# A change to a kernel

A Trainium2 kernel in raw Bass. Each change is traced through the code before it is run; then its result is given, and at the end why.

## The inputs

From the reference program:

~~~python
kernel_name = 'mk_conv_attn_hybrid_d4_conv_nchw512_r2_e3ce12'
~~~

The reference program's inputs, by name, type and shape:

~~~text
x: float32 [4, 256, 32, 32]
L0_conv_g_w: float32 [1, 256]
L0_conv_g_b: float32 [1]
L0_conv_theta_w: float32 [1, 256]
L0_conv_theta_b: float32 [1]
L0_conv_phi_w: float32 [1, 256]
L0_conv_phi_b: float32 [1]
L0_conv_w_w: float32 [256, 1]
L0_conv_w_b: float32 [256]
L0_conv_bn_gamma: float32 [256]
L0_conv_bn_beta: float32 [256]
L0_conv_bn_mean: float32 [256]
L0_conv_bn_var: float32 [256]
L0_conv_fc1_w: float32 [32, 256]
L0_conv_fc2_w: float32 [256, 32]
L1_conv_Wq: float32 [256, 256]
L1_conv_Wkv: float32 [512, 256]
L1_conv_Wo: float32 [256, 256]
L1_conv_bo: float32 [256]
L2_attn_ip_w: float32 [256, 256]
L2_attn_ip_b: float32 [256]
L2_attn_fw_ln_g: float32 [2, 256]
L2_attn_fw_ln_b: float32 [2, 256]
L2_attn_fw_slow_w: float32 [2, 776, 256]
L2_attn_fw_out_w: float32 [2, 256, 256]
L2_attn_ff_ln_g: float32 [256]
L2_attn_ff_ln_b: float32 [256]
L2_attn_ff_w1: float32 [1024, 256]
L2_attn_ff_b1: float32 [1024]
L2_attn_ff_w2: float32 [256, 1024]
L2_attn_ff_b2: float32 [256]
L2_ffn_input_patterns: float32 [1024, 256]
L2_ffn_process_input_weights: float32 [512, 1024]
L2_ffn_process_values: float32 [512, 128]
L2_ffn_output_input_weights: float32 [1024, 128]
L2_ffn_output_patterns: float32 [1024, 256]
L3_attn_w_qkv: float32 [256, 768]
L3_attn_conv_w: float32 [8, 8]
L3_attn_conv_b: float32 [8]
L3_attn_bn_gamma: float32 [8]
L3_attn_bn_beta: float32 [8]
L3_attn_w_out: float32 [256, 256]
L3_attn_b_out: float32 [256]
L3_ffn_w1: float32 [8, 256, 512]
L3_ffn_b1: float32 [8, 512]
L3_ffn_w2: float32 [8, 512, 256]
L3_ffn_b2: float32 [8, 256]
L3_ffn_wg: float32 [256, 8]
L3_ffn_bg: float32 [8]
~~~

## The kernel

This version passes the check below. Parts that the changes do not touch are left out, as marked.

~~~python
from contextlib import ExitStack
import concourse.bass as bass
from concourse import mybir
ALU = mybir.AluOpType
ACT = mybir.ActivationFunctionType
AX = mybir.AxisListType
F32 = mybir.dt.float32
P = 128
B, C, HW = 4, 256, 1024
T = B * HW
CH = C // P
GROUP = 512
NG = T // GROUP
TILE = 128
NT = T // TILE
HEADS, DH = 8, 32
# ... lines 17 to 28 left out
    def mark(self, ins):
        ins.then_inc(self.sem, 1)
        self.n += 1
    def sync(self):
        self.eng.wait_ge(self.sem, self.n)
    def done(self, ins):
        ins.then_inc(self.sem, 1)
        self.n += 1
        self.eng.wait_ge(self.sem, self.n)
# ... lines 38 to 42 left out
class Core:
# ... lines 44 to 51 left out
        self.bank = [self.psum[:, i, :] for i in range(8)]
    def sb(self, name, shape, ctx=None):
        return (ctx or self.ctx).enter_context(self.nc.sbuf_tensor(name, shape, F32))
# ... lines 55 to 58 left out
    def credit(eng, sem, n):
        eng.sem_inc(sem, n)
# ... lines 61 to 64 left out
    def const(self, name, lo=0, hi=P):
        return self.K[lo:hi, CONST[name], :]
# ... lines 67 to 72 left out
def load_stage(k):
    nc, d = k.nc, k.d
    s = k.sem("s_loaded")
    with nc.Block() as block:
        @block.sync
        def _(sp):
            sp.dma_start(k.K[:, :, :], d["const"]).then_inc(s, 16)
# ... lines 80 to 85 left out
def conv_stage(k):
# ... lines 87 to 89 left out
    with ExitStack() as ctx:
        sb = lambda n, s: k.sb(n, s, ctx)
# ... lines 92 to 100 left out
        inv = sb("c_inv", [P, 4, CH])
# ... lines 102 to 119 left out
        s_w, s_map, s_th, s_pool, s_fc1, s_hid, s_fc2, s_exp, s_gst, s_gavg, s_gvar, s_gsd, s_pg, s_img = (
            k.sem("s_c_" + n) for n in "w map th pool fc1 hid fc2 exp gst gavg gvar gsd pg img".split())
        s_var, s_std, s_vps, s_vm, s_ops, s_om, s_dch = (
            k.sem("s_c_" + n) for n in "var std vps vm ops om dch".split())
        bank = k.bank
        with nc.Block() as block:
# ... lines 126 to 134 left out
            def _(pe):
# ... lines 136 to 159 left out
                for src, w, sig, base, ready in ((pg, wv, s_vps, 0, None), (vm, wo, s_ops, 4, s_vm)):
                    if ready is not None:
                        pe.wait_ge(ready, 4)
                    for o in range(CH):
                        for n in range(2):
# ... lines 165 to 169 left out
                            mm.then_inc(sig, 1)
            @block.scalar
            def _(act):
                act.wait_ge(s_w, 96)
                act.wait_ge(s_var, 1)
                act.activation(inv[:, 1, :], inv[:, 0, :], ACT.Sqrt).then_inc(s_std, 1)
                with act.Fori(0, B) as b:
# ... lines 177 to 186 left out
                    act.activation(gate[:, 0, :], bank[7][:, 0:CH], ACT.Exp, scale=-1.0).then_inc(s_exp, 1)
                    act.wait_ge(s_gvar, b + 1)
                    act.activation(gv[:, 2, :], gv[:, 1, :], ACT.Sqrt).then_inc(s_gsd, 1)
                for sig, ready, dst, base in ((s_vm, s_vps, vm, 0), (s_om, s_ops, om, 4)):
                    for o in range(CH):
                        for n in range(2):
                            act.wait_ge(ready, 2 * o + n + 1)
                            act.activation(dst[:, o, 2 * n:2 * n + 2, :].rearrange("p b w -> p (b w)"),
                                           bank[base + 2 * o + n][:, 0:2 * W * W], ACT.Copy).then_inc(sig, 1)
            @block.vector
            def _(dve):
# ... lines 198 to 200 left out
                dve.tensor_scalar(inv[:, 0, :], vec("bn_var"), EPS, None, ALU.add).then_inc(s_var, 1)
# ... lines 202 to 210 left out
                with dve.Fori(0, B) as b:
# ... lines 212 to 224 left out
                    dve.tensor_tensor(pooled[:, :], pooled[:, :], inv[:, 3, :], ALU.add).then_inc(s_pool, 1)
# ... lines 226 to 273 left out
def norm_stage(k, name, src, dst, gain=None, shift=None):
    nc = k.nc
    HALF = NG // 2
    with ExitStack() as ctx:
# ... lines 278 to 282 left out
        s_zero, s_eps, s_mean, s_cen, s_sq, s_msq, s_std, s_rstd, s_bc, s_out, s_shift = (
            k.sem(f"s_{name}_{n}") for n in "zero eps mean cen sq msq std rstd bc out shift".split())
        bank = k.bank
        at = lambda ap, g: ap[:, :, GROUP * g:GROUP * g + GROUP]
        both = lambda ap: ap.unsqueeze(1).broadcast_to([P, CH, GROUP])
        with nc.Block() as block:
            @block.gpsimd
            def _(pool):
                pool.memset(eps[:, :], EPS)
                pool.memset(pick[:, :], 0.0).then_inc(s_zero, 1)
                pool.wait_ge(s_zero, 1)
                pool.memset(pick[:, HALF - 1:HALF], 1.0 / C).then_inc(s_eps, 1)
            @block.tensor
            def _(pe):
# ... lines 297 to 311 left out
                def spread(g):
                    pe.wait_ge(s_rstd, g // HALF + 1)
                    if g >= 3:
                        pe.wait_ge(s_out, g - 2)
                    r = g % HALF
                    pe.matmul(bank[5 + g % 3], k.const("ident")[0:HALF, r:r + 1].broadcast_to([HALF, P]),
                              rstd[:, g // HALF, :], start=True, stop=True).then_inc(s_bc, 1)
# ... lines 319 to 332 left out
            def _(act):
                k.load_table(act, ACT.Sqrt)
                act.wait_ge(s_eps, 1)
                def square(g):
# ... lines 337 to 339 left out
                    act.activation(sq[:, g % 3, :, :], at(dst, g), ACT.Square).then_inc(s_sq, 1)
# ... lines 341 to 344 left out
                def move(g):
                    if shift is not None:
                        act.wait_ge(s_out, g + 1)
                        for h in range(CH):
                            to = at(dst, g)[:, h, :]
                            act.activation(to, to, ACT.Identity, bias=k.vec(shift, h)).then_inc(s_shift, 1)
# ... lines 351 to 361 left out
            def _(dve):
                def centre(g):
                    dve.wait_ge(s_mean, g + 1)
                    dve.tensor_tensor(at(dst, g), at(src, g), both(bank[g % 3]), ALU.subtract).then_inc(s_cen, 1)
# ... lines 366 to 368 left out
                def scale(g):
                    dve.wait_ge(s_bc, g + 1)
                    dve.wait_ge(s_cen, g + 1)
                    if gain is None:
                        dve.tensor_tensor(at(dst, g), at(dst, g), both(bank[5 + g % 3]), ALU.mult).then_inc(s_out, 1)
                    else:
                        for h in range(CH):
                            to = at(dst, g)[:, h, :]
# ... lines 377 to 390 left out
def dense_stage(k, name, w_dram, src, dst, bias=None, add=False):
    nc = k.nc
    with ExitStack() as ctx:
        w = k.sb(f"{name}_w", [P, CH, C], ctx)
        s_w, s_mm, s_out = (k.sem(f"s_{name}_{n}") for n in "w mm out".split())
        bank = k.bank
        with nc.Block() as block:
# ... lines 398 to 413 left out
            def _(dve):
                k.credit(dve, s_out, 4)
                with dve.Fori(0, NG // 2) as i:
                    for u in range(2):
                        for o in range(CH):
                            dve.wait_ge(s_mm, i * 4 + 2 * u + o + 1)
                            to = dst[:, o, bass.ds(i * 2 * GROUP + u * GROUP, GROUP)]
# ... lines 421 to 429 left out
def ffn_stage(k, H, Y):
# ... lines 431 to 433 left out
    with ExitStack() as ctx:
# ... lines 435 to 438 left out
        s_w, s_up, s_relu, s_down, s_out = (k.sem(f"s_ff_{n}") for n in "w up relu down out".split())
        bank = k.bank
        with nc.Block() as block:
# ... lines 442 to 476 left out
            def _(dve):
                k.credit(dve, s_out, 4)
                with dve.Fori(0, NG // 2) as i:
                    for u in range(2):
                        for o in range(CH):
                            dve.wait_ge(s_down, i * 4 + 2 * u + o + 1)
                            to = Y[:, o, bass.ds(i * 2 * GROUP + u * GROUP, GROUP)]
# ... lines 484 to 487 left out
def fast_weight_stage(k, layer, H):
    nc, d = k.nc, k.d
    n_ = f"fw{layer}"
    HG = 4
    QKN = 2 * C
    with ExitStack() as ctx:
        sb = lambda n, s: k.sb(f"{n_}_{n}", s, ctx)
        w = sb("w", [P, CH, 3 * C + HEADS])
        stage = sb("stage", [P, CH, TILE])
        mx = sb("mx", [P, 16]); sm = sb("sm", [P, 16]); rs = sb("rs", [P, 16])
        dif = sb("dif", [P, QKN]); ex = sb("ex", [P, QKN])
        q = sb("q", [P, C]); kk = sb("kk", [P, 4, C])
        eb = sb("eb", [P, 3, HEADS])
# ... lines 501 to 519 stand in the diff
        rows = lambda c: slice(32 * c, 32 * c + 32)
        flat = lambda ap: ap.rearrange("p h j -> p (h j)")
        def bodies(body, eng, start=None):
            for i in range(-1, 4):
                body(i, i % 4, i + 1 < NT, i >= 0, i >= 1, i >= 2)
            with eng.Fori(1, NT // 4 - 1) as j:
                if start:
# ... lines 527 to 533 left out
        def since(i, n):
            return not isinstance(i, int) or i >= n
        with nc.Block() as block:
# ... lines 537 to 539 left out
            @block.gpsimd
            def _(pool):
                off = k.const("off")[:, 0:DH].unsqueeze(1).broadcast_to([P, HEADS, DH])
                def body(i, a, nxt, ch, so, rc):
                    if nxt:
                        pool.wait_ge(s_proj, i + 2)
                        pool.tensor_copy(stage[:, :, :], H[:, :, bass.ds((i + 1) * TILE, TILE)]).then_inc(s_staged, 1)
# ... lines 547 to 556 stand in the diff
            @block.tensor
            def _(pe):
                def project(i):
                    pe.wait_ge(s_staged, i + 1)
                    for b, (lo, hi) in ((0, (0, QKN)), (1, (QKN, 3 * C + HEADS))):
                        for h in range(CH):
                            mm = pe.matmul(bank[b][:, 0:hi - lo], stage[:, h, :], w[:, h, lo:hi],
                                           start=(h == 0), stop=(h == CH - 1))
                    mm.then_inc(s_proj, 1)
                def turn(i, a):
                    pe.wait_ge(s_qk, i + 1)
                    if since(i, 2):
                        pe.wait_ge(s_ptc, i - 1)
                    for c in range(2):
                        to = slice(P * c, P * c + P)
                        pe.transpose(bank[3][:, P * c:P * c + P], q[:, to], k.const("ident"))
                        pe.transpose(bank[3][:, C + P * c:C + P * c + P], kk[:, a, to], k.const("ident"))
                        mm = pe.transpose(bank[4][:, to], rhs[:, a % 2, 1, to], k.const("ident"))
                    mm.then_inc(s_tr, 1)
                def gram(a, half, sig):
                    for g in range(2):
                        for c in range(4):
                            for jb in range(2):
                                j = 2 * half + jb
                                at = 96 * (2 * g + half)
# ... lines 582 to 597 stand in the diff
                    mm.then_inc(s_pt, 1)
                def through_state(a, c):
                    for g in range(2):
                        at = slice(P * g + 32 * c, P * g + 32 * c + 32)
                        mm = pe.matmul(bank[6][rows(c), P * g:P * g + P], pkt[:, a % 2, at], M[:, g, :],
                                       start=True, stop=True)
                    mm.then_inc(s_ra, 1)
                def with_state(a, c):
                    for g in range(2):
                        for j in range(4):
                            pe.matmul(bank[7][rows(j), P * g + 32 * c:P * g + 32 * c + 32], M[rows(j), g, rows(j)],
                                      tr[rows(j), a, 1, g, rows(c)], start=(c == 0 and g == 0), stop=False)
                    for g in range(2):
                        for j in range(4):
                            at = P * g + 32 * j
                            mm = pe.matmul(bank[6][rows(j), C + at:C + at + 32], kk[rows(c), a, at:at + 32],
                                           U[rows(c), at:at + 32], start=True, stop=True)
                    mm.then_inc(s_rm, 1)
                def inside(a):
                    for g in range(2):
                        for j in range(HG):
                            hd = HG * g + j
                            mm = pe.matmul(bank[7][rows(j), P * g:P * g + P], U[:, DH * hd:DH * hd + DH],
                                           intra[:, a, 4 * (hd % 2) + hd // 2, :], start=False, stop=(g == 1))
                    mm.then_inc(s_intra, 1)
# ... lines 623 to 642 stand in the diff
                        pe.sem_inc(s_go, 1)
                        with_state(ra, 0)
                    if ch:
# ... lines 646 to 662 stand in the diff
                        with_state(ra, 1)
                    if nxt:
# ... lines 665 to 708 stand in the diff
                        with_state(ra, 3)
                        pe.wait_ge(s_in, r + 1)
                        inside(ra)
                pe.wait_ge(s_w, 16)
                k.credit(pe, s_proj, 1)
                bodies(body, pe)
            @block.scalar
            def _(act):
                def spread(to, of, scale, sig):
                    for c in range(4):
                        last = act.activation(to[rows(c), :, rows(c)], of[rows(c), :, :], ACT.Copy, scale=scale)
                    last.then_inc(sig, 1)
# ... lines 721 to 733 stand in the diff
                        spread(intra[:, a], qm, 1.0, s_in)
                    if nxt:
                        act.wait_ge(s_dif, i + 2)
# ... lines 737 to 754 stand in the diff
                            act.wait_ge(s_rm, i * 4 - 8)
                        act.activation(tr[:, (a + 1) % 4, 0, :, :], bank[4][:, 0:C].rearrange("p (g t) -> p g t", g=2),
                                       ACT.Copy)
# ... lines 758 to 769 stand in the diff
            @block.vector
            def _(dve):
                own = Steps(dve, s_dch)
                groups = lambda ap: ap.rearrange("p (g e) -> p g e", e=DH)
# ... lines 774 to 780 stand in the diff
                    dve.tensor_tensor(groups(dif[:, :]), groups(bank[0][:, :]), wide(mx[:, :], 16),
                                      ALU.subtract).then_inc(s_dif, 1)
                def sums(i):
                    dve.wait_ge(s_exp, i + 1)
                    own.mark(dve.tensor_reduce(sm[:, :], groups(ex[:, :]), AX.X, ALU.add))
                    own.done(dve.tensor_scalar(eb[:, 1, :], eb[:, 0, :], 1.0, None, ALU.add))
                    own.mark(dve.reciprocal(rs[:, :], sm[:, :]))
                    own.done(dve.reciprocal(eb[:, 2, :], eb[:, 1, :]))
                def softmax(i, a):
                    u = a % 2
                    if since(i, 1):
                        dve.wait_ge(s_tr, i)
                    own.mark(dve.tensor_tensor(groups(q[:, :]), groups(ex[:, 0:C]), wide(rs[:, 0:HEADS], HEADS), ALU.mult))
                    own.mark(dve.tensor_tensor(groups(kk[:, a, :]), groups(ex[:, C:QKN]), wide(rs[:, HEADS:16], HEADS),
# ... lines 795 to 799 left out
                def lower(i):
# ... lines 801 to 810 left out
                    dve.sem_inc(s_bg, 1)
                    own.mark(dve.tensor_tensor(l8[:, :, :], bg[:, :, :], small(1, HEADS), ALU.mult))
                    own.done(dve.tensor_tensor(z1[:, :, :], small(2, HEADS), l8t[:, :, :], ALU.subtract))
                    dve.sem_inc(s_l8, 1)
                def causal(i):
                    if since(i, 1):
                        dve.wait_ge(s_in, i)
                    for b in range(2):
                        own.mark(dve.tensor_tensor(qm[:, 4 * b:4 * b + 4, :], four(b)[:, :, 1, :], small(3, 4), ALU.mult))
                    own.sync()
                    dve.sem_inc(s_qm, 1)
                def corrected(r, a, c):
                    dve.wait_ge(s_ra, r * 4 + c + 1)
                    dve.tensor_tensor(U[rows(c), :], pu[rows(c), a % 2, :], bank[6][rows(c), 0:C],
                                      ALU.subtract).then_inc(s_u, 1)
                def state(r, c):
# ... lines 827 to 850 stand in the diff
                    if rc:
                        if since(r, 1):
                            dve.wait_ge(s_m, r * 5)
                            dve.wait_ge(s_intra, r)
                        dve.tensor_scalar(M[:, :, :], M[:, :, :], keep[:, bass.ds(r, 1)], None,
# ... lines 856 to 875 stand in the diff
                        corrected(r, ra, 2)
                    if nxt:
                        sums(i + 1)
                    if rc:
                        state(r, 2)
                    if nxt:
                        softmax(i + 1, (a + 1) % 4)
# ... lines 883 to 890 stand in the diff
                        state(r, 3)
                own.mark(dve.memset(keep[:, :], 1.0))
                own.sync()
                own.mark(dve.memset(keep[:, 0:NT:TPI], 0.0))
                own.mark(dve.memset(M[:, :, :], 0.0))
                own.mark(dve.memset(bank[6][:, C:2 * C], 0.0))
# ... lines 897 to 908 left out
def fast_weight_layer(k, H):
    with ExitStack() as ctx:
        Y = k.sb("Y", [P, CH, T], ctx)
# ... lines 912 to 922 left out
def pattern_stage(k, H, unsure):
# ... lines 924 to 932 left out
    with ExitStack() as ctx:
        sb = lambda n, s: k.sb(f"pt_{n}", s, ctx)
# ... lines 935 to 947 left out
        first = sb("first", [P, 2, 6])
# ... lines 949 to 951 left out
        at = sb("at", [P, 2]); mine = sb("mine", [P, 2, 8]); best = sb("best", [P, 2, 8]); kth = sb("kth", [P, 2, 2])
# ... lines 953 to 958 left out
        bank, psum = k.bank, k.psum
        flat = lambda ap: ap.rearrange("p b n -> p (b n)")
# ... lines 961 to 978 left out
        with nc.Block() as block:
            @block.sync
            def _(sp):
# ... lines 982 to 985 left out
                for to, n in ((w_proc, "pt_proc"), (w_val, "pt_val"), (w_out, "pt_out")):
                    sp.dma_start(to[:, :, :], d[n]).then_inc(s_w, 16)
# ... lines 988 to 1028 left out
            def _(pe):
# ... lines 1030 to 1039 left out
                def turn(s, u, b, chunks):
                    j = s - 3
                    pe.wait_ge(s_k, n_kept(j, u))
                    for c in range(chunks):
                        mm = pe.transpose(bank[b + c // 4][:, P * (c % 4):P * (c % 4) + P],
                                          acts[:, lane(j), u, P * c:P * c + P], k.const("ident"))
                    mm.then_inc(s_t, 1)
# ... lines 1047 to 1077 left out
                def to_result(s):
# ... lines 1079 to 1085 left out
                    for u in range(2):
# ... lines 1087 to 1091 left out
                        mm.then_inc(s_y, 1)
# ... lines 1093 to 1106 left out
            def _(act):
# ... lines 1108 to 1115 left out
                def turned_copy(s, u):
                    act.wait_ge(s_t, n_turn(s, u))
                    kind = turned(s)
                    if kind == PROC:
                        act.activation(flat(keptT[:, u, 0:N_PROC // P, :]), bank[6 + u], ACT.Copy).then_inc(s_tc, 1)
                    else:
                        b = (2, 0)[u] if kind == IN else (2, 6)[u]
                        act.activation(flat(keptT[:, u, :, :]), flat(psum[:, b:b + 2, :]), ACT.Copy).then_inc(s_tc, 1)
# ... lines 1124 to 1146 left out
                def aggregated(s, u):
                    j = s - 3
                    act.wait_ge(s_ag, n_of_layer(j, u))
                    act.activation(agg[:, u, :], bank[2 + u][:, 0:TILE], ACT.Copy).then_inc(s_agc, 1)
                def result(s, u):
                    j = s - 3
                    act.wait_ge(s_y, n_of_layer(j, u))
                    n = tile(j, u)
                    act.activation(H[:, :, TILE * n:TILE * n + TILE],
                                   bank[2 + 4 * u][:, 0:CH * TILE].rearrange("p (h t) -> p h t", h=CH),
                                   ACT.Copy).then_inc(s_yc, 1)
# ... lines 1158 to 1284 left out
def search_stage(k, H):
# ... lines 1286 to 1289 left out
    with ExitStack() as ctx:
        sb = lambda n, s: k.sb(f"ps_{n}", s, ctx)
# ... lines 1292 to 1302 left out
        (s_w, s_staged, s_a, s_g, s_k, s_t, s_tc, s_p, s_gp, s_top, s_ex, s_kp, s_tp, s_tpc, s_ag, s_agc,
         s_o, s_go, s_ko, s_to, s_toc, s_y, s_x, s_dch) = (k.sem(f"s_ps_{n}") for n in (
             "w staged a g k t tc p gp top ex kp tp tpc ag agc o go ko to toc y x dch").split())
        bank, psum = k.bank, k.psum
        with nc.Block() as block:
            @block.sync
            def _(sp):
                for to, n in ((w_in, "pt_in"), (w_proc, "pt_proc"), (w_val, "pt_val"), (w_out, "pt_out")):
                    sp.dma_start(to[:, :, :], d[n]).then_inc(s_w, 16)
# ... lines 1312 to 1318 left out
            def _(pe):
                pe.wait_ge(s_w, 80)
                k.credit(pe, s_a, 1)
                with pe.Fori(0, NT) as i:
                    pe.wait_ge(s_staged, i + 1)
                    pe.wait_ge(s_go, i + 1)
# ... lines 1325 to 1333 left out
                    mm.then_inc(s_t, 1)
# ... lines 1335 to 1362 left out
                    mm.then_inc(s_y, 1)
            @block.scalar
            def _(act):
                flat = lambda ap: ap.rearrange("p b n -> p (b n)")
                k.credit(act, s_go, 1)
                with act.Fori(0, NT) as i:
                    act.wait_ge(s_a, i + 2)
                    act.activation(acts[:, :], flat(psum[:, 0:2, :]), ACT.Gelu).then_inc(s_g, 1)
                    act.wait_ge(s_t, i + 1)
                    act.activation(flat(keptT[:, :, :]), flat(psum[:, 2:4, :]), ACT.Copy).then_inc(s_tc, 1)
# ... lines 1373 to 1377 left out
                    act.activation(flat(keptT[:, 0:4, :]), bank[5], ACT.Copy).then_inc(s_tpc, 1)
                    act.wait_ge(s_ag, i + 1)
                    act.activation(agg[:, :], bank[6][:, 0:TILE], ACT.Copy).then_inc(s_agc, 1)
                    act.wait_ge(s_o, i + 1)
                    act.activation(acts[:, :], flat(psum[:, 0:2, :]), ACT.Gelu).then_inc(s_go, 1)
                    act.wait_ge(s_to, i + 1)
                    act.activation(flat(keptT[:, :, :]), flat(psum[:, 2:4, :]), ACT.Copy).then_inc(s_toc, 1)
            @block.vector
            def _(dve):
# ... lines 1387 to 1395 left out
                with dve.Fori(0, NT) as i:
# ... lines 1397 to 1410 left out
                    dve.wait_ge(s_go, i + 2)
# ... lines 1412 to 1414 left out
                    dve.wait_ge(s_y, i + 1)
# ... lines 1416 to 1419 left out
def head_mixing_stage(k, H):
# ... lines 1421 to 1428 left out
    with ExitStack() as ctx:
        sb = lambda n, s: k.sb(f"hm_{n}", s, ctx)
# ... lines 1431 to 1457 left out
        bank, psum = k.bank, k.psum
        flat2 = lambda ap: ap.rearrange("p b n -> p (b n)")
        with nc.Block() as block:
# ... lines 1461 to 1470 left out
            def _(pool):
# ... lines 1472 to 1477 left out
                def weights(b, i, u):
                    pool.wait_ge(s_rinv, b * TI + i + 1)
                    pool.tensor_tensor(mix[:, u, :], kron[:, :, :].rearrange("p g n -> p (g n)"),
                                       rinv[:, u:u + 1].broadcast_to([P, HEADS * QT_]), ALU.mult).then_inc(s_mix, 1)
# ... lines 1482 to 1498 left out
            def _(pe):
# ... lines 1500 to 1503 left out
                with pe.Fori(0, B) as b:
# ... lines 1505 to 1559 left out
                    def turn(i, u, free=True):
                        pe.wait_ge(s_cp, b * TI + i + 2)
                        if free:
                            pe.wait_ge(s_ac, b * TI + i)
                        for m in range(MT):
                            mm = pe.transpose(bank[6 + m // 4][:, P * (m % 4):P * (m % 4) + P],
                                              Aq[:, u, P * m:P * m + P], k.const("ident"))
                        mm.then_inc(s_t, 1)
# ... lines 1568 to 1610 left out
            def _(act):
                k.load_table(act, ACT.Exp)
                with act.Fori(0, B) as b:
# ... lines 1614 to 1621 left out
                    def keep(i, u, fresh=False):
                        act.wait_ge(s_aq, b * TI + i + 1)
                        if not fresh:
                            act.wait_ge(s_t, b * TI + i - 1)
                            act.wait_ge(s_run, b * TI + i)
                            act.wait_ge(s_sq, b * TI + i - 1)
                        act.activation(Aq[:, u, :], flat2(psum[:, 4:6, :]), ACT.Copy).then_inc(s_cp, 1)
                    for pr in range(NPAIR):
                        act.wait_ge(s_q, b * 8 + 2 * pr + 2)
                        act.activation(q[:, pr, 512:HW], bank[2 * pr + 1], ACT.Copy, scale=SCALE).then_inc(s_q_act, 1)
                    for pr in range(NPAIR):
                        act.wait_ge(s_k, b * 4 + pr + 1)
                        act.activation(kt[:, pr, :], bank[pr], ACT.Copy).then_inc(s_k_ev, 1)
# ... lines 1635 to 1658 left out
            def _(dve):
                own = Steps(dve, s_pch)
                dve.wait_ge(s_w, 112)
                dve.tensor_tensor(kron[:, :, :], k.const("mkron").rearrange("p (g n) -> p g n", g=HEADS),
                                  wcol[:, :].unsqueeze(2).broadcast_to([P, HEADS, QT_]), ALU.mult).then_inc(s_kron, 1)
                dve.memset(sums[:, :], 0.0).then_inc(s_run, 1)
                dve.wait_ge(s_run, 1)
                with dve.Fori(0, B) as b:
# ... lines 1667 to 1670 left out
                    def inverse(i, u):
                        dve.wait_ge(s_ex, b * TI + i + 1)
                        dve.reciprocal(rinv[:, u:u + 1], rsum[:, u:u + 1]).then_inc(s_rinv, 1)
# ... lines 1674 to 1678 left out
                    def evacuate(i, t):
                        dve.wait_ge(s_t, b * TI + i + 1)
# ... lines 1681 to 1743 left out
                for h in range(CH):
                    for b in range(B):
                        to = H[:, h, HW * b:HW * b + HW]
# ... lines 1747 to 1749 left out
def expert_stage(k, H):
# ... lines 1751 to 1756 left out
    S = NS * NH
# ... lines 1758 to 1760 left out
    with ExitStack() as ctx:
        sb = lambda n, s: k.sb(f"ex_{n}", s, ctx)
# ... lines 1763 to 1766 left out
        before = sb("before", [P, P])
        zero = sb("zero", [P, C])
# ... lines 1769 to 1776 left out
        at = ctx.enter_context(nc.sbuf_tensor("ex_at", [P, 2, NT], U32))
# ... lines 1778 to 1782 left out
        got = sb("got", [P, 4, 2, C]); acc = sb("acc", [P, 2, C])
# ... lines 1784 to 1789 left out
        s_x, s_st, s_got = ([k.sem(f"s_ex_{n}{r}") for r in range(4)] for n in ("x", "st", "got"))
        bank = k.bank
# ... lines 1792 to 1796 left out
        with nc.Block() as block:
            @block.sync
            def _(sp):
                for to, n in ((wg[:, :, :], "ex_wg"), (bg[:, :], "ex_bg"), (num[:, :], "ex_num"),
                              (before[:, :], "ex_before")):
                    sp.dma_start(to, d[n]).then_inc(s_w, 16)
                sp.wait_ge(s_zero, 1)
# ... lines 1804 to 1857 left out
            def _(pe):
# ... lines 1859 to 1893 left out
                def turn(s, u):
                    pe.wait_ge(s_h, s + 1)
                    for f in range(FT):
                        mm = pe.transpose(bank[4 + u][:, P * f:P * f + P], hs[:, u, P * f:P * f + P], k.const("ident"))
                    mm.then_inc(s_turn, 1)
# ... lines 1899 to 1963 left out
            def _(dve):
# ... lines 1965 to 2031 left out
                def spread(s, u):
                    dve.wait_ge(s_xt, s + 1)
                    dve.tensor_copy(xt[:, u, :, :], bank[u][:, 0:C].rearrange("p (h n) -> p h n", h=CH)).then_inc(s_xtc, 1)
# ... lines 2035 to 2037 left out
                def result(s, j, r, first):
                    e = dve.value_load(owner[0:1, bass.ds(s, 1)], min_val=0, max_val=E - 1)
                    dve.wait_ge(s_down, s + 1)
                    if not first:
                        dve.wait_ge(s_st[r], j * 16)
                    dve.tensor_tensor(ys[:, r, :], bank[6][:, 0:C], b2[:, bass.ds(e, 1), :].rearrange("p e c -> p (e c)"),
                                      ALU.add).then_inc(s_y, 1)
# ... lines 2045 to 2052 left out
                def add(i):
                    dve.wait_ge(s_fold, i + 1)
                    to = X[:, :, bass.ds(i * P, P)]
# ... lines 2056 to 2090 left out
def pattern_layer(k, H):
    with ExitStack() as ctx:
        unsure = k.sb("unsure", [P, 2], ctx)
        flag = ctx.enter_context(k.nc.sbuf_tensor("flag", [1, 1], mybir.dt.int32))
# ... lines 2095 to 2097 left out
        rows = k.nc.values_load(flag[:, :], min_val=0, max_val=2 ** 20)
# ... lines 2099 to 2115 left out
def program(nc, d, out):
    with ExitStack() as ctx:
# ... lines 2118 to 2120 left out
        H = k.sb("H", [P, CH, T])
# ... lines 2122 to 2145 left out
def layout(inputs):
# ... lines 2147 to 2149 left out
    rows = lambda w: w.reshape(w.shape[0] // P, P, w.shape[1]).transpose(1, 0, 2)
# ... lines 2151 to 2215 left out
def kernel(**inputs):
# ... lines 2217 to 2225 left out
    got = run_bass_kernel_spmd(nc, [arrays], core_ids=[0]).results[0]["out_y"]
    return got.reshape(B, C, 32, 32)
~~~

## The check

Each version is built for the chip and then run in the instruction-level simulator with its race detector on. The run must end, and the outputs must be finite and agree with the reference within bounds. A version can fail by a data race, a semaphore race, a deadlock, NaN or inf, wrong values, a read of memory that it has not written, or a refusal by the build. The simulator fills memory that was never written with NaN and refuses most reads of bytes that still belong to an earlier tile. The race detector takes semaphore waits and drains, with what follows from them, as order. Queue order serves between TensorE's matmuls and transposes, except in the row-tile case below; on another engine it does not order a compute instruction's write after an earlier compute instruction's read, whatever the distance. It also counts as data races, when nothing orders them, two engines on one PSUM bank and 32-partition quadrant, reads included; two matmuls from different row tiles of one tiling mode into one bank and quadrant; and two Pool instructions in which different Q7 cores both read or both write the same 16 partitions, the cores being counted from each operand's start partition. A wait on an engine's compute instruction covers its earlier compute instructions. Most reads of SBUF or PSUM bytes last written under another tensor's name are refused, padding included.

## Change 1, to the kernel above

~~~diff
--- before.py
+++ after.py
@@ -501,19 +501,19 @@
         rhs = sb("rhs", [P, 2, 2, C])
         tr = sb("tr", [P, 4, 3, 2, TILE])
         compact = lambda n: sb(n, [P, HEADS, DH])
-        l8, l8t, bg, loff, qm, z1, z2, tt, z3, l2 = (
-            compact(n) for n in "l8 l8t bg loff qm z1 z2 tt z3 l2".split())
-        z3x, ntx = (sb(n, [P, HEADS, P]) for n in ("z3x", "ntx"))
-        r0, rk = sb("r0", [P, HEADS, 2, DH]), sb("rk", [P, HEADS, 2, DH])
+        l8, l8t, bg, loff, qm, z1, z2, tt, z3, l2, zn, nz, s1, inv = (
+            compact(n) for n in "l8 l8t bg loff qm z1 z2 tt z3 l2 zn nz s1 inv".split())
+        nn = sb("nn", [P, 2, HEADS, DH])
+        invx = sb("invx", [P, HEADS, P])
         pu = sb("pu", [P, 2, C]); pk = sb("pk", [P, C]); pkt = sb("pkt", [P, 2, C])
         U = sb("U", [P, C])
         intra = sb("intra", [P, 4, HEADS, P])
         keep = sb("keep", [P, NT])
         M = sb("M", [P, 2, P])
-        names = ("w zero staged proj dif exp qk tr trc ga gb bg l8 qm lo in t l2 tt z nt zx y r0 ap rk pu pt ptc "
-                 "ra u rm m intra fin go dch").split()
+        names = ("w zero staged proj dif exp qk tr trc ga gb bg l8 qm lo in t l2 tt z na zt nn zn nb s1 nz nc inv ix "
+                 "ap pu pt ptc ra u rm m intra fin go dch").split()
         (s_w, s_zero, s_staged, s_proj, s_dif, s_exp, s_qk, s_tr, s_trc, s_ga, s_gb, s_bg, s_l8, s_qm, s_lo, s_in,
-         s_t, s_l2, s_tt, s_z, s_nt, s_zx, s_y, s_r0, s_ap, s_rk, s_pu, s_pt, s_ptc,
+         s_t, s_l2, s_tt, s_z, s_na, s_zt, s_nn, s_zn, s_nb, s_s1, s_nz, s_nc, s_inv, s_ix, s_ap, s_pu, s_pt, s_ptc,
          s_ra, s_u, s_rm, s_m, s_intra, s_fin, s_go, s_dch) = (k.sem(f"s_{n_}_{n}") for n in names)
         bank = k.bank
         TPI = HW // TILE
@@ -547,10 +547,9 @@
                     if ch:
                         pool.wait_ge(s_bg, i + 1)
                         if since(i, 1):
-                            pool.wait_ge(s_t, i * 5)
+                            pool.wait_ge(s_na, i * 2)
                         pool.tensor_tensor(loff[:, :, :], bg[:, :, :], off, ALU.mult).then_inc(s_lo, 1)
-                for to in (z3x, ntx):
-                    pool.memset(to[:, :, :], 0.0).then_inc(s_zero, 1)
+                pool.memset(invx[:, :, :], 0.0).then_inc(s_zero, 1)
                 for a in range(4):
                     pool.memset(intra[:, a, :, :], 0.0).then_inc(s_zero, 1)
                 bodies(body, pool)
@@ -582,16 +581,20 @@
                                 mm = pe.matmul(bank[jb][rows(c), at:at + 96], tr[rows(j), a, 2, g, rows(c)],
                                                tr[rows(j), a, :, g, rows(c)], start=True, stop=True)
                     mm.then_inc(sig, 1)
-                def product(left, right):
+                def product(b, at, left, right, sig):
                     for n in range(HEADS):
-                        for b in range(4):
-                            mm = pe.matmul(bank[5][rows(b), DH * n:DH * n + DH], right[rows(b), n, :], left[rows(b), n, :],
-                                           start=True, stop=True)
-                    mm.then_inc(s_t, 1)
-                def solve(by, of, sig):
+                        for c in range(4):
+                            mm = pe.matmul(bank[b][rows(c), at + DH * n:at + DH * n + DH], right[rows(c), n, :],
+                                           left(rows(c), n), start=True, stop=True)
+                    mm.then_inc(sig, 1)
+                of = lambda m: lambda r, n: m[r, n, :]
+                one = lambda r, n: k.const("small")[r, 2 * DH:3 * DH]
+                def solve(a):
                     for n in range(HEADS):
-                        mm = pe.matmul(bank[2][:, 64 * n:64 * n + 64], by[:, n, :], of(n), start=True, stop=True)
-                    mm.then_inc(sig, 1)
+                        hd = DH * (2 * (n % 4) + n // 4)
+                        mm = pe.matmul(bank[2][:, 64 * n:64 * n + 64], invx[:, n, :], rhs[:, a % 2, :, hd:hd + DH],
+                                       start=True, stop=True)
+                    mm.then_inc(s_ap, 1)
                 def turn_keys():
                     for g in range(2):
                         mm = pe.transpose(bank[4][:, C + P * g:C + P * g + P], pk[:, P * g:P * g + P], k.const("ident"))
@@ -623,20 +626,20 @@
                 def body(i, a, nxt, ch, so, rc):
                     s, r = i - 1, i - 2
                     sa, ra = (a - 1) % 4, (a - 2) % 4
-                    given = lambda n: rhs[:, sa % 2, :, DH * (2 * (n % 4) + n // 4):DH * (2 * (n % 4) + n // 4) + DH]
-                    first = lambda n: r0[:, n, :, :]
-                    later = lambda n: rk[:, n, :, :]
                     if rc:
                         pe.wait_ge(s_ptc, r + 1)
                         pe.wait_ge(s_m, r * 5 + 1)
                         through_state(ra, 0)
-                    if so:
-                        pe.wait_ge(s_zx, s + 1)
-                        solve(z3x, given, s_y)
                     if ch:
                         pe.wait_ge(s_trc, i + 1)
                         pe.sem_inc(s_go, 1)
                         gram(a, 0, s_ga)
+                    if so:
+                        pe.wait_ge(s_nn, s + 1)
+                        pe.wait_ge(s_zn, s + 1)
+                        pe.sem_inc(s_go, 1)
+                        product(5, 0, of(nn[:, 0]), nn[:, 1], s_nb)
+                        product(2, C, of(zn), nn[:, 0], s_nb)
                     if rc:
                         pe.wait_ge(s_fin, r + 1)
                         pe.wait_ge(s_u, r * 4 + 1)
@@ -646,17 +649,18 @@
                         pe.wait_ge(s_ga, i + 1)
                         pe.sem_inc(s_go, 1)
                         gram(a, 1, s_gb)
-                    if so:
-                        pe.wait_ge(s_nt, s + 1)
-                        pe.wait_ge(s_r0, s + 1)
-                        solve(ntx, first, s_ap)
                     if rc:
                         pe.wait_ge(s_m, r * 5 + 2)
                         through_state(ra, 1)
+                    if so:
+                        pe.wait_ge(s_s1, s + 1)
+                        pe.wait_ge(s_nz, s + 1)
+                        pe.sem_inc(s_go, 1)
+                        product(2, 0, of(s1), nz, s_nc)
                     if ch:
                         pe.wait_ge(s_l8, i + 1)
                         pe.sem_inc(s_go, 1)
-                        product(l8, l8t)
+                        product(5, 0, of(l8), l8t, s_t)
                     if rc:
                         pe.wait_ge(s_u, r * 4 + 2)
                         pe.sem_inc(s_go, 1)
@@ -665,44 +669,43 @@
                         if ch:
                             pe.wait_ge(s_qm, i + 1)
                         project(i + 1)
-                    if so:
-                        pe.wait_ge(s_rk, s * 2 + 1)
-                        solve(ntx, later, s_ap)
                     if ch:
                         pe.wait_ge(s_l2, i + 1)
                         pe.sem_inc(s_go, 1)
-                        product(z1, l2)
+                        product(5, 0, of(z1), l2, s_t)
                     if rc:
                         pe.wait_ge(s_m, r * 5 + 3)
                         through_state(ra, 2)
+                    if so:
+                        pe.wait_ge(s_ix, s + 1)
+                        solve(sa)
                     if ch:
                         pe.wait_ge(s_z, i * 2 + 1)
                         pe.sem_inc(s_go, 1)
-                        product(z2, l2)
+                        product(5, 0, of(z2), l2, s_t)
                     if rc:
                         pe.wait_ge(s_u, r * 4 + 3)
                         pe.sem_inc(s_go, 1)
                         with_state(ra, 2)
-                    if so:
-                        pe.wait_ge(s_rk, s * 2 + 2)
-                        solve(ntx, later, s_ap)
                     if ch:
                         pe.wait_ge(s_tt, i + 1)
                         pe.sem_inc(s_go, 1)
-                        product(tt, l2)
+                        product(5, 0, of(tt), l2, s_t)
                     if rc:
                         pe.wait_ge(s_m, r * 5 + 4)
                         through_state(ra, 3)
                     if so:
                         pe.wait_ge(s_pu, s + 1)
                         turn_keys()
+                    if nxt:
+                        turn(i + 1, (a + 1) % 4)
                     if ch:
                         pe.wait_ge(s_z, i * 2 + 2)
                         pe.wait_ge(s_lo, i + 1)
                         pe.sem_inc(s_go, 1)
-                        product(z3, loff)
-                    if nxt:
-                        turn(i + 1, (a + 1) % 4)
+                        product(2, 0, one, z3, s_zt)
+                        product(5, 0, of(z3), loff, s_na)
+                        product(5, C, of(loff), z3, s_na)
                     if rc:
                         pe.wait_ge(s_u, r * 4 + 4)
                         pe.sem_inc(s_go, 1)
@@ -721,13 +724,17 @@
                 def body(i, a, nxt, ch, so, rc):
                     s, r = i - 1, i - 2
                     if so:
-                        act.wait_ge(s_y, s + 1)
+                        act.wait_ge(s_nb, s * 2 + 2)
+                        act.activation(flat(nz[:, :, :]), bank[2][:, C:2 * C], ACT.Copy).then_inc(s_nz, 1)
+                    if ch:
+                        act.wait_ge(s_t, i * 4 + 1)
+                        act.activation(flat(l2[:, :, :]), bank[5][:, 0:C], ACT.Copy).then_inc(s_l2, 1)
+                    if so:
+                        act.wait_ge(s_inv, s + 1)
                         if since(s, 1):
-                            act.wait_ge(s_pu, s)
-                        act.activation(r0[:, :, :, :].rearrange("p n y e -> p (n y e)"), bank[2], ACT.Copy).then_inc(s_r0, 1)
+                            act.wait_ge(s_ap, s)
+                        spread(invx, inv, 1.0, s_ix)
                     if ch:
-                        act.wait_ge(s_t, i * 5 + 1)
-                        act.activation(flat(l2[:, :, :]), bank[5][:, 0:C], ACT.Copy).then_inc(s_l2, 1)
                         act.wait_ge(s_qm, i + 1)
                         if since(i, 4):
                             act.wait_ge(s_intra, i - 3)
@@ -737,18 +744,13 @@
                         act.activation(ex[:, :], dif[:, :], ACT.Exp)
                         act.activation(eb[:, 0, :], bank[1][:, C:C + HEADS], ACT.Exp, scale=-1.0).then_inc(s_exp, 1)
                     if ch:
-                        act.wait_ge(s_t, i * 5 + 3)
+                        act.wait_ge(s_t, i * 4 + 3)
                         act.activation(flat(tt[:, :, :]), bank[5][:, 0:C], ACT.Copy).then_inc(s_tt, 1)
                     if so:
                         act.wait_ge(s_pt, s + 1)
                         if since(s, 2):
                             act.wait_ge(s_ra, s * 4 - 4)
                         act.activation(pkt[:, (a - 1) % 2, :], bank[4][:, C:2 * C], ACT.Copy).then_inc(s_ptc, 1)
-                    if ch:
-                        act.wait_ge(s_z, i * 2 + 2)
-                        spread(z3x, z3, 1.0, s_zx)
-                        act.wait_ge(s_t, i * 5 + 5)
-                        spread(ntx, bank[5][:, 0:C].rearrange("p (h j) -> p h j", j=DH), -1.0, s_nt)
                     if nxt:
                         act.wait_ge(s_tr, i + 2)
                         if since(i, 3):
@@ -758,12 +760,18 @@
                         act.activation(tr[:, (a + 1) % 4, 1:3, :, :],
                                        bank[3][:, :].rearrange("p (y g t) -> p y g t", y=2, g=2),
                                        ACT.Copy).then_inc(s_trc, 1)
+                    if ch:
+                        act.wait_ge(s_zt, i + 1)
+                        act.activation(flat(zn[:, :, :]), bank[2][:, 0:C], ACT.Copy).then_inc(s_zn, 1)
+                        act.wait_ge(s_na, i * 2 + 2)
+                        act.activation(nn[:, :, :, :].rearrange("p y h j -> p (y h j)"), bank[5], ACT.Copy,
+                                       scale=-1.0).then_inc(s_nn, 1)
                     if rc:
                         act.wait_ge(s_intra, r + 1)
                         act.activation(H[:, :, bass.ds(r * TILE, TILE)], bank[7][:, 0:C].rearrange("p (g t) -> p g t", g=2),
                                        ACT.Copy).then_inc(s_fin, 1)
                 k.load_table(act, ACT.Exp)
-                act.wait_ge(s_zero, 6)
+                act.wait_ge(s_zero, 5)
                 k.credit(act, s_fin, 1)
                 bodies(body, act)
                 act.wait_ge(s_fin, NT + 1)
@@ -774,7 +782,7 @@
                 wide = lambda ap, n: ap.unsqueeze(2).broadcast_to([P, n, DH])
                 four = lambda b: bank[b][:, 0:384].rearrange("p (n t j) -> p n t j", n=4, t=3)
                 small = lambda n, m: k.const("small")[:, DH * n:DH * n + DH].unsqueeze(1).broadcast_to([P, m, DH])
-                result = bank[5][:, 0:C].rearrange("p (h j) -> p h j", j=DH)
+                result = lambda b: bank[b][:, 0:C].rearrange("p (h j) -> p h j", j=DH)
                 def less_max(i):
                     dve.wait_ge(s_proj, i + 2)
                     own.done(dve.tensor_reduce(mx[:, :], groups(bank[0][:, :]), AX.X, ALU.max))
@@ -827,24 +835,27 @@
                     dve.wait_ge(s_rm, r * 4 + c + 1)
                     dve.tensor_tensor(M[:, :, :], M[:, :, :], bank[6][:, C:2 * C].rearrange("p (g j) -> p g j", g=2),
                                       ALU.add).then_inc(s_m, 1)
-                def solution(s, it):
-                    dve.wait_ge(s_ap, s * 3 + it + 1)
-                    dve.tensor_tensor(rk[:, :, :, :].rearrange("p n y e -> p (n y e)"), bank[2],
-                                      r0[:, :, :, :].rearrange("p n y e -> p (n y e)"), ALU.add).then_inc(s_rk, 1)
+                def series(s):
+                    dve.wait_ge(s_nb, s * 2 + 1)
+                    own.done(dve.tensor_tensor(s1[:, :, :], result(5), nn[:, 0], ALU.add))
+                    dve.tensor_tensor(s1[:, :, :], s1[:, :, :], small(2, HEADS), ALU.add).then_inc(s_s1, 1)
+                def inverse(s):
+                    dve.wait_ge(s_nc, s + 1)
+                    if since(s, 1):
+                        dve.wait_ge(s_ix, s)
+                    dve.tensor_tensor(inv[:, :, :], result(2), z3[:, :, :], ALU.add).then_inc(s_inv, 1)
                 def solved(s, a):
-                    dve.wait_ge(s_ap, s * 3 + 3)
+                    dve.wait_ge(s_ap, s + 1)
                     if since(s, 1):
                         dve.wait_ge(s_pt, s)
                     got = bank[2].rearrange("p (b m y e) -> p b m y e", b=2, m=4, y=2)
-                    was = r0[:, :, :, :].rearrange("p (b m) y e -> p b m y e", b=2)
                     for n, to in enumerate((pu[:, a % 2, :], pk[:, :])):
-                        own.mark(dve.tensor_tensor(to.rearrange("p (m b e) -> p b m e", m=4, b=2),
-                                                   got[:, :, :, n, :], was[:, :, :, n, :], ALU.add))
+                        own.mark(dve.tensor_copy(to.rearrange("p (m b e) -> p b m e", m=4, b=2), got[:, :, :, n, :]))
                     own.sync()
                     dve.sem_inc(s_pu, 1)
                 def factor(i, n, to, before):
-                    dve.wait_ge(s_t, i * 5 + n)
-                    dve.tensor_tensor(to[:, :, :], result, before[:, :, :], ALU.add).then_inc(s_z, 1)
+                    dve.wait_ge(s_t, i * 4 + n)
+                    dve.tensor_tensor(to[:, :, :], result(5), before[:, :, :], ALU.add).then_inc(s_z, 1)
                 def body(i, a, nxt, ch, so, rc):
                     s, r = i - 1, i - 2
                     sa, ra = (a - 1) % 4, (a - 2) % 4
@@ -856,20 +867,20 @@
                                           ALU.mult).then_inc(s_m, 1)
                         corrected(r, ra, 0)
                         state(r, 0)
+                    if so:
+                        series(s)
                     if ch:
                         lower(i)
-                    if so:
-                        solution(s, 0)
                     if rc:
                         corrected(r, ra, 1)
+                    if so:
+                        inverse(s)
                     if ch:
                         causal(i)
                     if rc:
                         state(r, 1)
                     if nxt:
                         less_max(i + 1)
-                    if so:
-                        solution(s, 1)
                     if ch:
                         factor(i, 2, z2, z1)
                     if rc:
@@ -883,8 +894,6 @@
                     if so:
                         solved(s, sa)
                     if ch:
-                        if since(i, 1):
-                            dve.wait_ge(s_y, i)
                         factor(i, 4, z3, z2)
                     if rc:
                         corrected(r, ra, 3)
~~~

### Trace

1. Hunks in order.
   - Declarations: `z3x, ntx, r0, rk` go. `zn nz s1 inv`, `nn` and `invx` come. Semaphores `nt zx y r0 rk` go, and `na zt nn zn nb s1 nz nc inv ix` come.
   - Pool: the `loff` guard becomes `s_na, i * 2`, and one `invx` memset replaces two.
   - PE helpers: `product(b, at, left, right, sig)`, `of`, `one`, and a single `solve(a)` on bank 2.
   - PE body: the early `solve(z3x, given, s_y)` goes. Products on banks 5 and 2 come after gram 0 and after through_state 1. `solve(sa)` sits after through_state 2. `turn` moves ahead of the z3 products.
   - ACT: `nz`, `spread(invx, inv)`, `zn` and `nn` copies; `s_t` counts by 4; `s_zero` 5.
   - DVE: `series`, `inverse`, a copying `solved`, `factor` by 4, and the `s_y` wait removed.

2. Names and space. The name string has 16 entries to `in`, 18 from `t` to `ptc` and 8 from `ra`: 42. The unpacking tuple lists the same 42 in the same order. Per partition, 4+4+2+2 KiB leave and 4+2+4 KiB come, so space shrinks. `s_zero` gets 1 + 4 = 5 increments, matching ACT's wait. `invx` is zeroed by Pool before ACT fills its diagonal blocks, and PE reads it only after `s_ix`. The body of `k.sem` is left out, so a semaphore limit cannot be counted.

3. Algebra. `product` yields right.T @ left. With Z = z3, the bank 5 halves are loff.T Z and Z.T loff. Scaled by -1, they give nn[0] = N and nn[1] = N.T. `one` is columns 64:96 of `small`, the same columns as `small(2, ...)`, used as the identity in `z1`. So zn = Z.T.
   Next, nn1.T nn0 = N², and nn0.T zn = (ZN).T = nz. `series` makes s1 = N² + N + I. nz.T s1 = ZN + ZN² + ZN³, and `inverse` adds Z.
   The old code gave (I + N.T + N.T² + N.T³) Z.T b, and the new inv.T b is the same. Head order `2 * (n % 4) + n // 4` is kept. Values agree.

4. Does bank 5 conflict? The z3 products end at `s_na` 2i+2, and ACT reads the bank for `nn`. PE's next write there waits `s_nn, s + 1`. DVE reads N² after `s_nb` 2s+1, while PE may be writing bank 2 only. PE returns to bank 5 after `s_s1` and `s_l8`. Row tile c always writes quadrant c, so no two row tiles meet. Closed.

5. Does bank 2 conflict? Its sequence is: `zt` product, ACT `zn` read, `s_zn`, product at C, ACT `nz` read, `s_nz`, product at 0, DVE `inverse` read, `s_inv`, ACT spread, `s_ix`, `solve`, DVE `solved`, `s_pu`, and the next `zt` product after `pe.wait_ge(s_pu, s + 1)`. Each handover has its wait. At i=0 no earlier user of bank 2 exists in the stage. Closed.

6. Buffer reuse.
   - `inv`: rewritten after `dve.wait_ge(s_ix, s)`.
   - `invx`: rewritten after `act.wait_ge(s_ap, s)`.
   - `loff`: both readers are covered by `s_na` 2i.
   - `nn`: DVE's read in `series` reaches PE through `s_s1`, ahead of `s_na`, which ACT awaits.
   - `z3`: `inverse(s)` reads it and `factor(i, 4)` writes it on DVE, where queue order does not serve. The path `s_inv`, `s_ix`, `solve`, tt product, `s_t` 4i+4 orders them.
   The removed `s_y` wait guarded ACT's read of `z3` in `spread(z3x, z3, 1.0, s_zx)`, which is gone; PE's reads of `z3` lie before that same `s_t`.

7. Deadlock, at a middle trip i=5 (s=4, r=3). PE passes gram 0, then the N products (`s_nn` 5 from ACT's body 4), then with_state 0 and gram 1. ACT makes nz and DVE makes s1, so PE reaches `s_nc`. DVE's `lower` needs the grams only in its printed part. `corrected(r, ra, 1)` needs `s_ra` 14, issued before the `s_s1` wait. `inverse` then needs `s_nc` 5. ACT's l2 needs `s_t` 21, then comes `s_inv` 5. PE's solve needs `s_ix` 5. `turn` needs `s_qk` 7 from `softmax(6)`, which stands before `solved` and `factor(i, 4)` on DVE. No cycle in the printed lines.

8. `rhs` has two slots, and its reader moved. `solve(sa)` in body i reads `rhs[:, a % 2, ...]` of tile i-1. `softmax(i + 1)`, with `u = a % 2`, belongs to slot (i+1)%2, the same one. Formerly the only `rhs` read by a solve was `solve(z3x, given, s_y)`, near the start of the PE body. DVE's `less_max` wait `s_proj, i + 2` covered it, because `project(i + 1)` follows it on PE. The new read stands after `project(i + 1)`, after the `z1, l2` product and after through_state 2. Which DVE wait now covers it before softmax?

9. Middle trip, i=5. Before `softmax(6)`, DVE runs `state(r, 2)`, waiting `s_rm` 4·3+3 = 15. That comes from `with_state(ra, 2)`, which PE issues after `solve(sa)`. A wait on that matmul covers the earlier solve, so steady trips are ordered. The last trip has nxt false and no softmax.

10. First trips. The flags are `body(i, i % 4, i + 1 < NT, i >= 0, i >= 1, i >= 2)`. At i=-1 and i=0 `so` is false. At i=1, `so` and `nxt` are true and `rc` is false: `solve(0)` reads `rhs[:, 0]` on PE, and DVE runs `softmax(2, 2)` with u=0. `state(r, 2)` and `corrected(r, ra, 2)` are absent.
    DVE's waits before that softmax:
    - `series(0)`: `s_nb` 1.
    - `lower(1)`: its waits are not all printed, but it must finish before PE's `l8` product, itself ahead of solve.
    - `inverse(0)`: `s_nc` 1, ahead of solve.
    - `causal(1)`: `s_in` 1, ACT's spread in body 0.
    - `less_max(2)`: `s_proj` 3, from `project(2)`, before solve.
    - `factor(1, 2)`: `s_t` 4+2 = 6, the `z1, l2` product, before solve.
    - `sums(2)`: `s_exp` 3. ACT reaches it through `s_nb` 2, `s_t` 5, `s_inv` 1, `s_qm` 2 and `s_dif` 3, none after solve.
    - `softmax(2)`: `s_tr` 2, from `turn(1)` in body 0.
    `s_ap` 1 is awaited only in `solved(0)`, after the softmax, and in ACT's spread of the next body. `s_t` 7, the first later product, is awaited by ACT only after the exp.

11. Could lines 795 to 799 hold the missing wait? They are left out and finish `kk` and the rest of softmax, including the writes of `rhs`. They are untouched, and the count on `s_ap` changed from three per tile to one. The old order needed no wait there for this read, by step 8. With none there, the DVE write of `rhs[:, 0]` and the PE read in `solve(0)` are concurrent. Both wait only on earlier work: solve on `s_ix` 1, softmax on `s_exp` 3.

12. Weighing. Values, banks, counts and reuse of the new buffers close, and no cycle appears. The surviving fault is the moved read of `rhs` at i=1, where `with_state(ra, 2)` does not yet exist to cover it. Detection rests on missing order rather than timing, so a data race is forecast first. Wrong values would only follow if softmax overtook the solve. The unprinted softmax lines are the remaining doubt.

Verdict before the run: it fails with a data race (chance of passing: 14 in 100).

### Result

The version failed with a data race.

~~~text
RaceCondition: Single-core race (core 0)
WRITE(fw0_rhs) without proper synchronization with prior op READ(fw0_rhs) which is PE instruction #669, but this WRITE is only synchronized with PE instructions through #668.
Prior Instruction I-1593 :  PE Matmult wait:S[s_fw0_ix]>=1 out=[dt.float32@psum_set+1024:[[4096, 128], [1, 64]]] in=[dt.float32@fw0_rhs_set:[[1024, 128], [256, 2], [1, 32]], dt.float32@fw0_invx_set:[[1024, 128], [1, 128]]] start_tensor_calc=True stop_tensor_calc=True tile_size=(128, 128) tile_position=(0, 0) 
Current Instruction I-7749 : DVE TensorTensor out=[dt.float32@fw0_rhs_set:[[1024, 128], [1, 256]]] in=[dt.float32@psum_set+512:[[4096, 128], [1, 256]], dt.float32@fw0_eb_set+16:[[24, 128], [1, 8], [0, 32]]] op=AluOpType.mult  update:S[s_fw0_dch]++1
  Fil
~~~

## Trying a fix

Step 10 found it: the solve matmul waiting `s_fw0_ix` >= 1, PE #669, reads `fw0_rhs`; DVE's write reaches only #668. The `Fil` tail is cut. `softmax(i, a)` must await tile i-2's solve, `s_ap` i-1, covering every trip; only i=1 lacks cover.

~~~diff
--- before.py
+++ after.py
@@ -797,4 +797,6 @@
                 def softmax(i, a):
                     u = a % 2
+                    if since(i, 2):
+                        dve.wait_ge(s_ap, i - 1)
                     if since(i, 1):
                         dve.wait_ge(s_tr, i)
~~~

`solve` raises `s_ap` once per tile on its last matmul, so `softmax(2)` waits for 1 and all of `solve(0)` precedes the write. No cycle is visible: `inverse`, `causal`, `factor(i, 2)` and `state(r, 1)` stand before softmax and supply what PE needs to reach `solve`. No memory or semaphore is added. Left-out lines, or a later race hidden behind this one, remain the risk, but passing is likely. Chance of passing: 85 in 100.

The patched version passed the check.

The run confirms that the added `s_ap` wait closes the reported race and the check finds no deadlock or second fault behind it; a chip was not tried. It cures the fault. At i=1 it also holds back softmax's `q` and `kk` writes until the solve ends, which only `rhs` needs; in later trips `state(r, 2)` already gives that order. The try was wrong to list `factor(i, 2)` among what PE needs to reach `solve`: its `s_z` is awaited by PE only after `solve`. `series` and `lower`, which PE does need there for `s_s1` and `s_l8`, also stand before softmax, so no cycle arises. The change is kept whole, and the printed lines show no other place to mend.

## Why change 1 failed

The deciding rule is the check's: between engines only waits and drains, with what follows from them, give order. Before the change the solve's `rhs` read stood ahead of `project(i + 1)`, so the wait in `less_max(i + 1)` covered it.

A chip is exposed too: the Trainium skill's architecture page says that engines synchronize only through semaphores and that unsynced access is a real hazard.

The trace in hindsight. The forecast was right, and steps 8 to 10 decided it: slot parity, the late solve, and the absent `state(r, 2)` at i=1.

Step 10 is false in "`less_max(2)`: `s_proj` 3". The wait is 2+2 = 4, and credit 1 plus `project(0)`, `project(1)` and `project(2)` gives 4. The conclusion stands, since `project(2)` is before the solve.

Step 4 is false in "PE may be writing bank 2 only". `through_state(ra, 1)` may also write bank 6 there, and `gram(a, 1, s_gb)` banks 0 and 1, though neither writes bank 5.

Step 7 is false in "DVE's `lower` needs the grams only in its printed part". The printed lines of `lower` hold no wait on PE; any such wait is in the lines left out.

Step 11 rested on left-out softmax lines. The message settles that doubt: the `rhs` write is there with no covering wait.

To carry over. When a read of a reused buffer moves later in a software-pipelined body, find the wait that now orders the next writer on another engine after it, and repeat this for the first and last trips, where the stage that supplies that wait may be switched off.
